# A change to a kernel

A Trainium2 kernel in raw Bass for eight cores. Each change is traced through the code before it is run; then its result is given, and at the end why.

## The inputs

From the reference program:

~~~python
kernel_name = 'mk_sandwich_d1_jaxref_4096_957ae6'
~~~

The reference program's inputs, by name, type and shape, before any split over the cores:

~~~text
L0_attn_u: float32 [4, 4096, 4096]
L0_attn_Lambda_ri: float32 [64, 2]
L0_attn_p_ri: float32 [64, 2]
L0_attn_q_ri: float32 [64, 2]
L0_attn_Vc_ri: float32 [64, 64, 2]
L0_attn_Ct_ri: float32 [1, 64, 2]
L0_attn_Bp: float32 [64, 1]
L0_attn_D: float32 [1]
L0_attn_log_step: float32 [1]
L0_ffn_gate_qweight: int32 [512, 11008]
L0_ffn_gate_scales: float32 [32, 11008]
L0_ffn_gate_qzeros: int32 [32, 1376]
L0_ffn_gate_g_idx: int32 [4096]
L0_ffn_up_qweight: int32 [512, 11008]
L0_ffn_up_scales: float32 [32, 11008]
L0_ffn_up_qzeros: int32 [32, 1376]
L0_ffn_up_g_idx: int32 [4096]
L0_ffn_down_qweight: int32 [1376, 4096]
L0_ffn_down_scales: float32 [86, 4096]
L0_ffn_down_qzeros: int32 [86, 512]
L0_ffn_down_g_idx: int32 [11008]
~~~

## The kernel

This version passes the check below. Parts that the changes do not touch are left out, as marked.

~~~python
import numpy as np
import ml_dtypes
import concourse.bass as bass
import concourse.mybir as mybir
from concourse.bass_utils import run_bass_kernel_spmd
F32 = mybir.dt.float32
BF16 = mybir.dt.bfloat16
U16 = mybir.dt.uint16
AF = mybir.ActivationFunctionType
ALU = mybir.AluOpType
P = 128
D = 4096
TOK = 2048
NT = TOK // P
INTER = 11008
NCH = INTER // P
EPS = 1e-5
NPL = 4
NG = 8
NBANK = 5
GB = [5, 6, 3, 4]
UB = [0, 1, 2, 7]
XSB = 7
NGRP = 22
RING = 4
NMG = 8
NKB = 11
TGW = 16384
UNITS = [(mg, kb) for mg in range(NMG) for kb in range(NKB)]
REM = [(0, 0), (2, 0), (0, 1), (2, 1), (1, 0), (1, 1)]
def inter_order():
    out = []
    for c in range(NCH):
        p = np.arange(P)
        if c < 80:
            kb, r = divmod(c, 8)
            s, h = divmod(r, 2)
            out.append(1024 * kb + 8 * p + 4 * h + s)
        else:
            third, nib = REM[c - 80]
            out.append(10240 + 2 * (128 * third + p) + nib)
    return np.concatenate(out)
def build_program():
    nc = bass.Bass("TRN2", target_bir_lowering=False)
    def dram_in(name, shape, dt):
        return nc.dram_tensor(name, list(shape), dt, kind="ExternalInput")
# ... lines 47 to 57 left out
    zq_h = {m: dram_in("zq" + m, [P, 736], U16) for m in "gu"}
    qd_h = dram_in("qwd", [NMG, NKB, P, 1024], U16)
    sd_h = dram_in("scd", [NCH, D], F32)
    zqd_h = dram_in("zqd", [P, 688], U16)
# ... lines 62 to 64 left out
    out_h = nc.dram_tensor("out", [TOK, D], F32, kind="ExternalOutput")
    x1_h = nc.dram_tensor("x1_scr", [TOK, D], F32, kind="Internal")
    kpad_h = nc.dram_tensor("kpad_scr", [4224], BF16, kind="Internal")
    zc_h = {m: nc.dram_tensor("zc_" + m, [NCH, D], U16, kind="Internal") for m in "gu"}
    zcd_h = nc.dram_tensor("zc_d", [NCH, D], U16, kind="Internal")
    hs_h = nc.dram_tensor("h_scr", [4, P, NCH, 512], BF16, kind="Internal")
    wd_h = nc.dram_tensor("wd_scr", [NMG, P, NCH, 512], BF16, kind="Internal")
    base = (nc.sbuf_base + 31) // 32 * 32
    top = nc.sbuf_top
    def sba(name, shape, dt, at):
        nbytes = int(np.prod(shape[1:])) * mybir.dt.size(dt)
        assert at % 32 == 0 and base + at + nbytes <= top, (name, at, nbytes)
        return nc.alloc_sbuf_tensor_at(name, list(shape), dt, offset=base + at)
    def run(start, end):
        cur = [start]
        def place(name, shape, dt):
            at = (cur[0] + 31) // 32 * 32
            cur[0] = at + int(np.prod(shape[1:])) * mybir.dt.size(dt)
            assert cur[0] <= end, (name, cur[0], end)
            return sba(name, shape, dt, at)
        return place
    XT = 4096
    R0 = XT + 131072
    keep = run(0, XT)
    ident = keep("ident", [P, P], BF16)
    ssm = keep("ssm_s", [P, 12], F32)
# ... lines 91 to 98 left out
    st4 = [keep(f"st4_{i}", [P, 48], F32) for i in range(4)]
    xt = sba("xt", [P, 65536], BF16, XT)
    xps = xt[:].ap[0][0]
    def xt_ap(col, dims):
        return bass.AP(xt[:].tensor, xt[:].offset + col, [[xps, P]] + dims)
    def ubf(c):
        return xt[:, 3 * TGW + c * 512 + 256:3 * TGW + c * 512 + 384]
    def uT(c):
        return xt[:, 3 * TGW + c * 512 + 384:3 * TGW + c * 512 + 512]
    pa = run(XT, XT + 32768)
    tan = pa("tan_s", [P, 2048], F32)
    dd = pa("dd", [P, 2048], F32)
    den = pa("den", [P, 2048], F32)
    rr = pa("rr", [P, 2048], F32)
    pz = run(XT + 32768, XT + 65536)
    zs = {m: pz("zs" + m, [P, 736], U16) for m in "gu"}
    zu = {m: pz("zu" + m, [P, 2752], U16) for m in "gu"}
    zsd = pz("zsd", [P, 688], U16)
    zud = pz("zud", [P, 2752], U16)
    pb = run(XT + 65536, XT + 98304)
    dr = pb("dr", [P, 2048], F32)
    tab128 = pb("tab128_s", [P, 544], F32)
    tab32 = pb("tab32_s", [32, 608], F32)
    vct = pb("vct_s", [64, 256], F32)
    bp = pb("bp_s", [64, 1], F32)
    kk = pb("kk", [P, 256], F32)
    step = pb("step", [P, 1], F32)
    sig = pb("sig", [P, 1], F32)
    nsig = pb("nsig", [P, 1], F32)
    lam = pb("lam", [P, 2], F32)
    l2 = pb("l2", [P, 1], F32)
    sc1 = pb("sc1", [P, 1], F32)
    pr4 = [pb(f"pr{i}", [P, 4], F32) for i in range(4)]
    vab = pb("vab", [P, 8], F32)
    vr2 = pb("vr2", [P, 16], F32)
    vd2 = pb("vd2", [P, 16], F32)
    w1 = pb("w1", [P, 32], F32)
    ta = [pb(f"ta{i}", [P, 32], F32) for i in range(8)]
    nn = pb("nn", [P, 32], F32)
    rn = pb("rn", [P, 32], F32)
    kr = pb("kr", [P, 32], F32)
    ki = pb("ki", [P, 32], F32)
    aa = [pb(f"aa{i}", [P, 32], F32) for i in range(2)]
    m12 = pb("m12", [32, 512], F32)
    ktb = pb("ktb", [32, P], BF16)
    toep = sba("toep", [P, D], BF16, R0)
    xb = [sba(f"xb{i}", [P, D], F32, R0 + 8192 + 16384 * i) for i in range(3)]
    xr = [sba(f"xr{i}", [P, 1024], F32, R0 + 57344 + 4096 * i) for i in range(2)]
    x1n = sba("x1n", [P, D], BF16, R0 + 65536)
    p0 = run(R0, R0 + 8192)
    silu = [p0(f"silu{i}", [P, 512], F32) for i in range(4)]
    p1 = run(R0 + 24576, R0 + 40960)
    p2 = run(R0 + 40960, R0 + 57344)
    p3 = run(R0 + 8192, R0 + 24576)
    wt = {"g": p1("wt_g", [P, D], BF16), "u": p2("wt_u", [P, D], BF16)}
    qw = {"g": [p1("qw_g0", [P, 1024], U16), p3("qw_g1", [P, 1024], U16)],
          "u": [p2("qw_u0", [P, 1024], U16), p3("qw_u1", [P, 1024], U16)]}
    sc = {"g": [p1("sc_g0", [P, 512], F32), p3("sc_g1", [P, 512], F32)],
          "u": [p2("sc_u0", [P, 512], F32), p3("sc_u1", [P, 512], F32)]}
    zz = {"g": [p1("zz_g0", [P, 512], U16), p3("zz_g1", [P, 512], U16)],
          "u": [p1("zz_u0", [P, 512], U16), p3("zz_u1", [P, 512], U16)]}
    t16 = [p1("t16a", [P, 1024], U16), sba("t16b", [P, 1024], U16, R0 + 73728)]
    hT = p3("hT", [P, TOK], BF16)
    qd = p3("qd", [P, 1024], U16)
    p4 = run(R0 + 55296, R0 + 65536)
    sd = p4("sd", [P, 1536], F32)
    zd = p4("zd", [P, 1536], U16)
    wdo = sba("wdo", [P, D], BF16, R0 + 65536)
    hb = sba("hb", [P, NCH * 512], BF16, XT)
    orow = [sba(f"orow{i}", [P, D], F32, at) for i, at in
            enumerate([XT + 88064, XT + 104448, R0 + 8192, R0 + 24576])]
    xrow = [sba("xrow0", [P, D], F32, R0 + 40960), sba("xrow1", [P, D], F32, XT + 120832)]
    ring = [sba(f"ring{i}", [P, 2048], BF16, R0 + 57344 + 4096 * i) for i in range(RING)]
    pbank = [nc.psum_tensor(f"pb{i}", [P, 512], F32).__enter__() for i in range(8)]
    def pbf(i):
        return pbank[i][:].bitcast(BF16)
    def colap(t, off, dims, rows=P):
        a = t[:]
        return bass.AP(a.tensor, a.offset + off, [[a.ap[0][0], rows]] + dims)
    def twice(t, n):
        return colap(t, 0, [[0, 2], [1, n]])
    sems = {}
    for nm in ["d_par", "d_tan", "d_tab", "d_id", "d_z", "d_zst", "d_kp", "d_toep",
               "d_x00", "d_x01", "d_x10", "d_x11", "d_x20", "d_x21",
               "d_xr0", "d_xr1", "d_x1s0", "d_x1s1",
               "d_g0", "d_g1", "d_u0", "d_u1", "d_wl", "d_wst", "d_hst",
               "d_hl0", "d_hl1", "d_hl2", "d_hl3",
               "d_r0", "d_r1", "d_r2", "d_r3", "d_xw0", "d_xw1",
               "d_o0", "d_o1", "d_o2", "d_o3",
               "p_a", "p_u", "p_conv", "p_xs", "p_g", "p_up", "p_d",
               "v_seq", "v_a", "v_vec", "v_rec", "v_z", "v_s1", "v_y", "v_s2", "v_x1", "v_s3",
               "v_wg", "v_wu", "v_wd", "v_h", "v_s4", "v_f",
               "a_seq", "a_a", "a_s1", "a_un", "a_uT", "a_r2", "a_nbx", "a_x1n", "a_xt",
               "a_silu", "a_ev", "a_f"]:
        sems[nm] = nc.alloc_semaphore(name=nm)
    for q in range(NGRP):
        sems[f"d_h{q}"] = nc.alloc_semaphore(name=f"d_h{q}")
    S = type("S", (), sems)
    d_x = [[S.d_x00, S.d_x01], [S.d_x10, S.d_x11], [S.d_x20, S.d_x21]]
    d_xr = [S.d_xr0, S.d_xr1]
    d_x1s = [S.d_x1s0, S.d_x1s1]
    d_w = {"g": [S.d_g0, S.d_g1], "u": [S.d_u0, S.d_u1]}
    d_hl = [S.d_hl0, S.d_hl1, S.d_hl2, S.d_hl3]
    d_r = [S.d_r0, S.d_r1, S.d_r2, S.d_r3]
    d_xw = [S.d_xw0, S.d_xw1]
    d_o = [S.d_o0, S.d_o1, S.d_o2, S.d_o3]
    d_h = [sems[f"d_h{q}"] for q in range(NGRP)]
    v_w = {"g": S.v_wg, "u": S.v_wu}
    p_c = {"g": S.p_g, "u": S.p_up}
    seen = {}
    def W(eng, tag, sem, val):
        if val <= 0 or seen.get((tag, sem.name), 0) >= val:
            return
        seen[(tag, sem.name)] = val
        eng.wait_ge(sem, val)
    def n_g(t, g):
        return NG * t + NG - g
    def tg_outer(m, i):
        return (m == "g" and i == 0) or (m == "u" and i == NCH - 1)
    def n_plane(m, i, s):
        if s == NPL - 1:
            return 7 * i + 7
        return 7 * i + (4 + s if tg_outer(m, i) else 1 + s)
    def n_bank(m, i, tg):
        if tg_outer(m, i) and tg < 3:
            return 7 * i + tg + 1
        return 7 * i + 4 + tg
    def n_wgrp(M, q):
        return 25 * M + (25 if q == NGRP - 1 else q + 1)
    def n_obank(M, tt):
        return 25 * M + 22 + tt
    def extra(i):
        return 1 <= i <= 6
    def units_by(i):
        return min(len(UNITS), i + 1 + min(i, 6))
    blk = nc.Block().__enter__()
    @blk.sync
    def _(sy):
        sy.dma_start(out=ssm[:], in_=sp_h.ap()).then_inc(S.d_par, 16)
        sy.dma_start(out=vct[:], in_=vct_h.ap()).then_inc(S.d_par, 16)
        sy.dma_start(out=bp[:], in_=bp_h.ap()).then_inc(S.d_par, 16)
        for h in range(2):
            sy.dma_start(out=tan[64 * h:64 * h + 64, :],
                         in_=bass.AP(tan_h, 2048 * h, [[0, 64], [1, 2048]])
                         ).then_inc(S.d_tan, 16)
        sy.dma_start(out=tab128[:], in_=tab128_h.ap()).then_inc(S.d_tab, 16)
        sy.dma_start(out=tab32[:], in_=tab32_h.ap()).then_inc(S.d_tab, 16)
        sy.dma_start(out=ident[:], in_=idb_h.ap()).then_inc(S.d_id, 16)
        sy.dma_start(out=bass.AP(kpad_h, 0, [[P, 1], [1, P]]),
                     in_=zero_h.ap()).then_inc(S.d_kp, 16)
        def load_x(t):
            for h in range(2):
                sy.dma_start(out=xb[t % 3][:, 2048 * h:2048 * h + 2048],
                             in_=bass.AP(x_h, t * P * D + 2048 * h, [[D, P], [1, 2048]])
                             ).then_inc(d_x[t % 3][h], 16)
        load_x(0)
# ... lines 255 to 258 left out
        sy.wait_ge(S.v_a, 6)
        sy.dma_start(out=bass.AP(kpad_h, P, [[P, 32], [1, P]]),
                     in_=ktb[:]).then_inc(S.d_kp, 16)
        sy.wait_ge(S.d_kp, 32)
        sy.dma_start(out=toep[:], in_=bass.AP(kpad_h, 1, [[1, P], [1, D]])
                     ).then_inc(S.d_toep, 16)
        load_x(2)
        def load_xr(t, q):
            W(sy, "sy", S.v_x1, 4 * t + q - 1)
            sy.dma_start(out=xr[q % 2][:],
                         in_=bass.AP(x_h, t * P * D + 1024 * q, [[D, P], [1, 1024]])
                         ).then_inc(d_xr[q % 2], 16)
        def store_x1(t, h):
            sy.wait_ge(S.v_x1, 4 * t + 2 * h + 2)
            sy.dma_start(out=bass.AP(x1_h, t * P * D + 2048 * h, [[D, P], [1, 2048]]),
                         in_=xb[t % 3][:, 2048 * h:2048 * h + 2048]
                         ).then_inc(d_x1s[h], 16)
        def load_w(m, i):
            W(sy, "sy", v_w[m], NPL * (i - 1))
            ds = d_w[m][i % 2]
            sy.dma_start(out=qw[m][i % 2][:],
                         in_=bass.AP(qw_h[m], i * P * 1024, [[1024, P], [1, 1024]])
                         ).then_inc(ds, 16)
            sy.dma_start(out=sc[m][i % 2][:],
                         in_=bass.AP(sc_h[m], i * D, [[512, 8], [0, 16], [1, 512]])
                         ).then_inc(ds, 16)
            sy.dma_start(out=zz[m][i % 2][:],
                         in_=bass.AP(zc_h[m], i * D, [[512, 8], [0, 16], [1, 512]])
                         ).then_inc(ds, 16)
        load_xr(0, 0)
        load_xr(0, 1)
        sy.wait_ge(S.v_z, 3)
        for m in "gu":
            sy.dma_start(out=bass.AP(zc_h[m], 0, [[32, P], [D, NCH], [1, 32]]),
                         in_=zu[m][:]).then_inc(S.d_zst, 16)
        sy.dma_start(out=bass.AP(zcd_h, 0, [[2752, P], [1, 2752]]),
                     in_=zud[:]).then_inc(S.d_zst, 16)
        for m_ in range(NT):
# ... lines 297 to 322 left out
        def load_unit(u):
            mg, kb = UNITS[u]
            sy.dma_start(out=qd[:], in_=bass.AP(qd_h, (mg * NKB + kb) * P * 1024,
                                                [[1024, P], [1, 1024]])
                         ).then_inc(S.d_wl, 16)
            if kb < 10:
                at = 8 * kb * D + 512 * mg
                sy.dma_start(out=sd[:, 0:512],
                             in_=bass.AP(sd_h, at, [[D, 8], [0, 16], [1, 512]])
                             ).then_inc(S.d_wl, 16)
                sy.dma_start(out=zd[:, 0:512],
                             in_=bass.AP(zcd_h, at, [[D, 8], [0, 16], [1, 512]])
                             ).then_inc(S.d_wl, 16)
                return
            for k, third in enumerate((0, 2, 1)):
                at = (80 + 2 * third) * D + 512 * mg
                sy.dma_start(out=sd[:, 512 * k:512 * k + 512],
                             in_=bass.AP(sd_h, at, [[D, 2], [0, 64], [1, 512]])
                             ).then_inc(S.d_wl, 16)
                sy.dma_start(out=zd[:, 512 * k:512 * k + 512],
                             in_=bass.AP(zcd_h, at, [[D, 2], [0, 64], [1, 512]])
                             ).then_inc(S.d_wl, 16)
        def store_unit(u):
            mg, kb = UNITS[u]
            n = 8 if kb < 10 else 6
            sy.wait_ge(S.v_wd, NPL * (u + 1))
            sy.dma_start(out=bass.AP(wd_h, mg * P * NCH * 512 + 8 * kb * 512,
                                     [[NCH * 512, P], [1, 512 * n]]),
                         in_=wdo[:, 0:512 * n]).then_inc(S.d_wst, 16)
        def store_h(i):
            sy.wait_ge(S.v_h, 4 * i + 4)
            sy.dma_start(out=bass.AP(hs_h, 512 * i, [[NCH * 512, P], [P * NCH * 512, 4], [1, 512]]),
                         in_=hT[:].rearrange("p (a b) -> p a b", a=4)).then_inc(S.d_hst, 16)
        def load_ring(n):
            M, q = divmod(n, NGRP)
            if n >= RING:
                W(sy, "sy", S.p_d, n_wgrp((n - RING) // NGRP, (n - RING) % NGRP))
            wide = min(4, NCH - 4 * q) * 512
            sy.dma_start(out=ring[n % RING][:, 0:wide],
                         in_=bass.AP(wd_h, (M % NMG) * P * NCH * 512 + q * 2048,
                                     [[NCH * 512, P], [1, wide]])
                         ).then_inc(d_r[n % RING], 16)
        def load_h(b, q):
            wide = min(4, NCH - 4 * q) * 512
            sy.dma_start(out=hb[:, q * 2048:q * 2048 + wide],
                         in_=bass.AP(hs_h, b * P * NCH * 512 + q * 2048,
                                     [[NCH * 512, P], [1, wide]])
                         ).then_inc(d_h[q], 16)
        load_unit(0)
        done = 0
        for i in range(NCH):
            if i + 1 < NCH:
                load_w("g", i + 1)
                load_w("u", i + 1)
            if i > 0:
                store_h(i - 1)
            for u in range(done, units_by(i)):
                store_unit(u)
                if u + 1 < len(UNITS):
                    load_unit(u + 1)
            done = units_by(i)
            if i == NCH - 3:
                sy.wait_ge(S.d_wst, 16 * len(UNITS))
                for n in range(RING):
                    load_ring(n)
        sy.wait_ge(S.d_hst, 16 * (NCH - 1))
        for q in range(NGRP):
            W(sy, "sy", S.p_up, n_bank("u", NCH - 1, q // 8))
            if q == NGRP - 1:
                for tg in range(4):
                    sy.wait_ge(S.v_h, 4 * (NCH - 1) + tg + 1)
                    sy.dma_start(out=bass.AP(hs_h, tg * P * NCH * 512 + 512 * (NCH - 1),
                                             [[NCH * 512, P], [1, 512]]),
                                 in_=hT[:, 512 * tg:512 * tg + 512]).then_inc(d_hl[tg], 16)
                sy.wait_ge(d_hl[0], 16)
            load_h(0, q)
        for tg in range(1, 4):
            sy.wait_ge(d_hl[tg], 16)
        for n in range(RING, 4 * NMG * NGRP):
            load_ring(n)
            b, k = divmod(n - RING, NMG * NGRP)
            if k >= 7 * NGRP and b < 3:
                load_h(b + 1, k - 7 * NGRP)
    @blk.gpsimd
    def _(g):
        for h in range(2):
            g.wait_ge(d_x1s[h], 16 * NT)
        g.wait_ge(S.p_up, 7 * NCH)
        g.wait_ge(S.v_h, 4 * NCH)
        g.wait_ge(S.d_wst, 16 * len(UNITS))
        def load_xrow(j):
            g.dma_start(out=xrow[j % 2][:], in_=bass.AP(x1_h, j * P * D, [[D, P], [1, D]])
                        ).then_inc(d_xw[j % 2], 16)
        load_xrow(0)
        load_xrow(1)
        for j in range(NT):
            for h in range(2):
                g.wait_ge(S.v_f, 2 * j + h + 1)
                g.dma_start(out=bass.AP(out_h, j * P * D + 2048 * h, [[D, P], [1, 2048]]),
                            in_=orow[j % 4][:, 2048 * h:2048 * h + 2048]
                            ).then_inc(d_o[j % 4], 16)
            if j + 2 < NT:
                load_xrow(j + 2)
        for tt in range(4):
            g.wait_ge(d_o[tt], 128)
    @blk.scalar
    def _(sc_):
        seq = 0
        sc_.wait_ge(S.d_par, 48)
        sc_.activation(out=step[:], in_=ssm[:, 10:11], func=AF.Exp).then_inc(S.a_a, 1)
        for p in range(4):
            sc_.wait_ge(S.v_a, 2)
            sc_.activation(out=den[:, 512 * p:512 * p + 512], in_=dd[:, 512 * p:512 * p + 512],
                           func=AF.Square).then_inc(S.a_a, 1)
        def norm_u(t):
            nonlocal seq
            sc_.wait_ge(S.v_s1, t + 1)
            sc_.activation(out=r1[:, t:t + 1], in_=mv1[:, 2 * t + 1:2 * t + 2], func=AF.Ln,
                           bias=eps_t[:, 0:1]).then_inc(S.a_seq, 1)
            seq += 1
            sc_.wait_ge(S.a_seq, seq)
            sc_.activation(out=r1[:, t:t + 1], in_=r1[:, t:t + 1], func=AF.Exp,
                           scale=-0.5).then_inc(S.a_seq, 1)
            seq += 1
            sc_.wait_ge(S.a_seq, seq)
            sc_.mul(b1[:, t:t + 1], nm1[:, t:t + 1], r1[:, t:t + 1]).then_inc(S.a_seq, 1)
            seq += 1
            sc_.mul(s1[:, t:t + 1], ssm[:, 11:12], r1[:, t:t + 1]).then_inc(S.a_s1, 1)
            sc_.wait_ge(S.a_seq, seq)
            W(sc_, "a", S.p_u, NG * t)
            for h in (1, 0):
                sc_.activation(out=xt_ap(3 * TGW + 383 + 8192 * h, [[512, 16], [-1, 128]]),
                               in_=xb[t % 3][:, 2048 * h:2048 * h + 2048].rearrange(
                                   "p (a b) -> p a b", a=16),
                               func=AF.Identity, scale=r1[:, t:t + 1],
                               bias=b1[:, t:t + 1]).then_inc(S.a_un, 1)
        def copy_u(t, g):
            W(sc_, "a", S.p_u, n_g(t, g))
            if t > 0:
                W(sc_, "a", S.p_conv, n_g(t - 1, g))
            sc_.activation(out=xt_ap(3 * TGW + 4 * g * 512 + 384, [[512, 4], [1, 128]]),
                           in_=pbf(5 + g % 2)[:, 0:512].rearrange("p (a b) -> p a b", a=4),
                           func=AF.Identity).then_inc(S.a_uT, 1)
        def copy_x(t, s):
            sc_.wait_ge(S.p_xs, 4 * t + s + 1)
            W(sc_, "a", S.d_zst, 48)
            if t == NT - 2:
                W(sc_, "a", S.p_u, NG * NT)
            if t == NT - 1:
                W(sc_, "a", S.p_conv, NG * NT)
            sc_.activation(out=xt_ap((t // 4) * TGW + 8 * s * 512 + (t % 4) * 128,
                                     [[512, 8], [1, 128]]),
                           in_=pbf(XSB).rearrange("p (a b) -> p a b", a=8),
                           func=AF.Identity).then_inc(S.a_xt, 1)
        def scale_y(t):
            nonlocal seq
            sc_.wait_ge(S.v_s2, t + 1)
            sc_.activation(out=r2[:, t:t + 1], in_=mv2[:, 2 * t + 1:2 * t + 2], func=AF.Ln,
                           bias=eps_t[:, 0:1]).then_inc(S.a_seq, 1)
            seq += 1
            sc_.wait_ge(S.a_seq, seq)
            sc_.activation(out=r2[:, t:t + 1], in_=r2[:, t:t + 1], func=AF.Exp,
                           scale=-0.5).then_inc(S.a_r2, 1)
            sc_.wait_ge(S.a_r2, t + 1)
            sc_.mul(nbx[:, t:t + 1], nm2[:, t:t + 1], r2[:, t:t + 1]).then_inc(S.a_nbx, 1)
# ... lines 488 to 506 left out
                               bias=b3[:, t:t + 1]).then_inc(S.a_x1n, 1)
        norm_u(0)
        for g in range(NG - 1, -1, -1):
            copy_u(0, g)
        for t in range(NT + 1):
            if t >= 1:
                scale_y(t - 1)
            if t + 1 < NT:
                norm_u(t + 1)
            if t >= 1:
                norm_x1(t - 1)
            more = t + 1 < NT
            if more:
                copy_u(t + 1, 7)
                copy_u(t + 1, 6)
                copy_u(t + 1, 5)
                copy_u(t + 1, 4)
            if t >= 1:
                copy_x(t - 1, 0)
            if more:
                copy_u(t + 1, 3)
            if t >= 1:
                copy_x(t - 1, 1)
            if more:
                copy_u(t + 1, 2)
            if t >= 1:
                copy_x(t - 1, 2)
            if more:
                copy_u(t + 1, 1)
            if t >= 1:
                copy_x(t - 1, 3)
            if more:
                copy_u(t + 1, 0)
        for i in range(NCH):
            for tg in range(4):
                sc_.wait_ge(S.p_g, n_bank("g", i, tg))
                W(sc_, "a", S.v_h, 4 * (i - 1) + tg + 1)
                sc_.activation(out=silu[tg][:], in_=pbank[GB[tg]][:],
                               func=AF.Silu).then_inc(S.a_silu, 1)
        for b in range(4):
            for mg in range(NMG):
                M = b * NMG + mg
                banks = GB if M % 2 == 0 else UB
                for tt in range(4):
                    sc_.wait_ge(S.p_d, n_obank(M, tt))
                    if M == 0:
                        W(sc_, "a", S.p_up, 7 * NCH)
                        for tg in range(4):
                            W(sc_, "a", d_hl[tg], 16)
                    if mg == 0:
                        W(sc_, "a", d_o[tt], 32 * b)
                    sc_.activation(out=orow[tt][:, 512 * mg:512 * mg + 512],
                                   in_=pbank[banks[tt]][:],
                                   func=AF.Identity).then_inc(S.a_ev, 1)
            for tt in range(4):
                j = 4 * b + tt
                sc_.wait_ge(S.v_s4, j + 1)
                sc_.activation(out=r4[:, j:j + 1], in_=mv4[:, 2 * j + 1:2 * j + 2], func=AF.Ln,
                               bias=eps_t[:, 0:1]).then_inc(S.a_seq, 1)
                seq += 1
                sc_.wait_ge(S.a_seq, seq)
                sc_.activation(out=r4[:, j:j + 1], in_=r4[:, j:j + 1], func=AF.Exp,
                               scale=-0.5).then_inc(S.a_seq, 1)
                seq += 1
                sc_.wait_ge(S.a_seq, seq)
                W(sc_, "a", S.a_nbx, j + 1)
                sc_.activation(out=c4[:, j:j + 1], in_=nm4[:, j:j + 1], func=AF.Identity,
                               scale=r4[:, j:j + 1], bias=nbx[:, j:j + 1]).then_inc(S.a_seq, 1)
                seq += 1
                sc_.wait_ge(S.a_seq, seq)
                for h in range(2):
                    half = orow[tt][:, 2048 * h:2048 * h + 2048]
                    sc_.activation(out=half, in_=half, func=AF.Identity,
                                   scale=r4[:, j:j + 1], bias=c4[:, j:j + 1]).then_inc(S.a_f, 1)
    @blk.vector
    def _(v):
        seq = 0
        def self_tick(inst):
            nonlocal seq
            inst.then_inc(S.v_seq, 1)
            seq += 1
        self_tick(v.memset(eps_t[:], EPS))
        self_tick(v.memset(vr2[:], 0.0))
        self_tick(v.memset(vd2[:], 0.0))
        v.wait_ge(S.a_a, 1)
        self_tick(v.tensor_scalar(out=sig[:], in0=step[:], scalar1=0.5, scalar2=None, op0=ALU.mult))
        self_tick(v.tensor_scalar(out=nsig[:], in0=step[:], scalar1=-0.5, scalar2=None, op0=ALU.mult))
        v.wait_ge(S.v_seq, seq)
        v.tensor_scalar(out=lam[:], in0=ssm[:, 0:2], scalar1=sig[:, 0:1], scalar2=None,
                        op0=ALU.mult).then_inc(S.v_a, 1)
        v.wait_ge(S.d_tan, 32)
        v.wait_ge(S.v_a, 1)
        v.tensor_scalar(out=dd[:], in0=tan[:], scalar1=lam[:, 1:2], scalar2=None,
                        op0=ALU.subtract).then_inc(S.v_a, 1)
        self_tick(v.tensor_tensor(out=l2[:], in0=lam[:, 0:1], in1=lam[:, 0:1], op=ALU.mult))
        self_tick(v.tensor_tensor(out=sc1[:], in0=lam[:, 0:1], in1=nsig[:], op=ALU.mult))
        v.wait_ge(S.p_a, 1)
        self_tick(v.tensor_copy(out=ssm[:, 6:8], in_=pbank[1][:, 0:2]))
        l_re = colap(ssm, 2, [[2, 2], [0, 2]])
        l_im = colap(ssm, 3, [[2, 2], [0, 2]])
# ... lines 607 to 609 left out
        def p22(i):
            return colap(pr4[i], 0, [[2, 2], [1, 2]])
# ... lines 612 to 630 left out
        def stats_x(t):
            for h in range(2):
                v.wait_ge(d_x[t % 3][h], 16 * (t // 3 + 1))
                for k in range(4 * h, 4 * h + 4):
                    self_tick(v.bn_stats(out=st1[t % 2][:, 6 * k:6 * k + 6],
                                         in_=xb[t % 3][:, 512 * k:512 * k + 512]))
            v.wait_ge(S.v_seq, seq)
            self_tick(v.bn_aggr(out=mv1[:, 2 * t:2 * t + 2], in_=st1[t % 2][:]))
            v.wait_ge(S.v_seq, seq)
            v.tensor_scalar(out=nm1[:, t:t + 1], in0=mv1[:, 2 * t:2 * t + 1], scalar1=-1.0,
                            scalar2=None, op0=ALU.mult).then_inc(S.v_s1, 1)
# ... lines 642 to 655 left out
        def kc(k):
            return colap(kk, k, [[8, 32]])
# ... lines 658 to 727 left out
        def stats_y(t):
            v.wait_ge(S.v_seq, seq)
            self_tick(v.bn_aggr(out=mv2[:, 2 * t:2 * t + 2], in_=st2[t % 2][:]))
            v.wait_ge(S.v_seq, seq)
            v.tensor_scalar(out=nm2[:, t:t + 1], in0=mv2[:, 2 * t:2 * t + 1], scalar1=-1.0,
                            scalar2=None, op0=ALU.mult).then_inc(S.v_s2, 1)
# ... lines 734 to 749 left out
        def take_y(t):
            v.wait_ge(S.a_s1, t + 1)
            v.wait_ge(S.a_un, 2 * t + 2)
            for g in range(NG - 1, -1, -1):
                n = n_g(t, g)
                cut = xb[t % 3][:, 512 * g:512 * g + 512]
                v.wait_ge(S.p_conv, n)
                v.scalar_tensor_tensor(out=cut, in0=cut, scalar=s1[:, t:t + 1],
                                       in1=pbank[(n - 1) % NBANK][:],
                                       op0=ALU.mult, op1=ALU.add).then_inc(S.v_y, 1)
                v.wait_ge(S.v_y, n)
                self_tick(v.bn_stats(out=st2[t % 2][:, 6 * g:6 * g + 6], in_=cut))
        done_at = (None, 0)
        def unpack_pair(src, s0):
            sem, val = done_at
            for k in range(2):
                if sem is not None:
                    v.wait_ge(sem, val + k)
                self_tick(v.tensor_scalar(out=t16[k][:], in0=src[:], scalar1=4 * (s0 + k),
                                          scalar2=15, op0=ALU.logical_shift_right,
                                          op1=ALU.bitwise_and))
        def pair(t, n=512):
            return t[:, 0:2 * n].rearrange("p (a b) -> p a b", a=2)
# ... lines 773 to 793 left out
        def deq_unit(u):
            nonlocal done_at
            mg, kb = UNITS[u]
            v.wait_ge(S.d_wl, sum(48 if UNITS[x][1] < 10 else 112 for x in range(u + 1)))
            W(v, "v", S.d_wst, 16 * u)
            W(v, "v", S.p_xs, 4 * NT)
            for s0 in (0, 2):
                unpack_pair(qd, s0)
                one = kb == 10 and s0 == 2
                for k in range(2):
                    v.wait_ge(S.v_seq, seq - 1)
                    t_in, t_out = t16[k], t16[k].bitcast(BF16)
                    if one:
                        self_tick(v.tensor_tensor(out=t_out[:, 0:512], in0=t_in[:, 0:512],
                                                  in1=zd[:, 1024:1536], op=ALU.subtract))
                    else:
                        self_tick(v.tensor_tensor(out=pair(t_out), in0=pair(t_in),
                                                  in1=pair(zd) if kb == 10 else twice(zd, 512),
                                                  op=ALU.subtract))
                for k in range(2):
                    v.wait_ge(S.v_seq, seq - 1 + k)
                    t_in = t16[k].bitcast(BF16)
                    if one:
                        at = 2048 + 512 * k
                        v.tensor_tensor(out=wdo[:, at:at + 512], in0=t_in[:, 0:512],
                                        in1=sd[:, 1024:1536], op=ALU.mult).then_inc(S.v_wd, 1)
                    else:
                        at = 1024 * (s0 + k)
                        v.tensor_tensor(
                            out=wdo[:, at:at + 1024].rearrange("p (a b) -> p a b", a=2),
                            in0=pair(t_in), in1=pair(sd) if kb == 10 else twice(sd, 512),
                            op=ALU.mult).then_inc(S.v_wd, 1)
                done_at = (S.v_wd, NPL * u + s0 + 1)
        def make_h(i):
            if i > 0:
                v.wait_ge(S.d_hst, 16 * i)
            for tg in range(4):
                v.wait_ge(S.a_silu, 4 * i + tg + 1)
                v.wait_ge(S.p_up, n_bank("u", i, tg))
                v.tensor_tensor(out=hT[:, 512 * tg:512 * tg + 512], in0=silu[tg][:],
                                in1=pbank[UB[tg]][:], op=ALU.mult).then_inc(S.v_h, 1)
        for t in range(NT + 1):
            if t >= 1:
                stats_y(t - 1)
            if t + 1 < NT:
                stats_x(t + 1)
            if t == 0:
                unpack_z()
            if t >= 1:
                make_x1(t - 1)
            if t == NT - 1:
                deq("g", 0)
            if t < NT:
                take_y(t)
        deq("u", 0)
        done = 0
        for i in range(NCH):
            if i > 0:
                deq("g", i)
                make_h(i - 1)
                deq("u", i)
            for u in range(done, units_by(i)):
                deq_unit(u)
            done = units_by(i)
        make_h(NCH - 1)
        for b in range(4):
            for mg in range(NMG):
                M = b * NMG + mg
                for tt in range(4):
                    v.wait_ge(S.a_ev, 4 * M + tt + 1)
                    self_tick(v.bn_stats(out=st4[tt][:, 6 * mg:6 * mg + 6],
                                         in_=orow[tt][:, 512 * mg:512 * mg + 512]))
            for tt in range(4):
                j = 4 * b + tt
                v.wait_ge(S.v_seq, seq)
                self_tick(v.bn_aggr(out=mv4[:, 2 * j:2 * j + 2], in_=st4[tt][:]))
                v.wait_ge(S.v_seq, seq)
                v.tensor_scalar(out=nm4[:, j:j + 1], in0=mv4[:, 2 * j:2 * j + 1], scalar1=-1.0,
                                scalar2=None, op0=ALU.mult).then_inc(S.v_s4, 1)
            for tt in range(4):
                j = 4 * b + tt
                v.wait_ge(d_xw[j % 2], 16 * (j // 2 + 1))
                for h in range(2):
                    half = orow[tt][:, 2048 * h:2048 * h + 2048]
                    v.wait_ge(S.a_f, 2 * j + h + 1)
                    v.tensor_tensor(out=half, in0=half,
                                    in1=xrow[j % 2][:, 2048 * h:2048 * h + 2048],
                                    op=ALU.add).then_inc(S.v_f, 1)
    @blk.tensor
    def _(te):
        te.wait_ge(S.d_par, 48)
        te.matmul(pbank[1][:, 0:1], vct[:, 0:P], bp[:], start=True, stop=True)
        te.matmul(pbank[1][:, 1:2], vct[:, P:2 * P], bp[:], start=True,
                  stop=True).then_inc(S.p_a, 1)
        te.wait_ge(S.v_vec, 2)
        for p in range(4):
            te.wait_ge(S.v_rec, p + 1)
            for l0 in range(4 * p, 4 * p + 4):
                o = pbank[0][:, 16 * l0:16 * l0 + 16]
                te.matmul(o, rr[:, P * l0:P * l0 + P], vr2[:], start=True, stop=False)
                inst = te.matmul(o, dr[:, P * l0:P * l0 + P], vd2[:], start=False, stop=True)
        inst.then_inc(S.p_a, 1)
        te.wait_ge(S.d_tab, 32)
        te.wait_ge(S.v_a, 4)
        te.matmul(pbank[2][0:32, 0:256], aa[0][:], tab128[:, 32:288], start=True, stop=False)
        te.matmul(pbank[2][0:32, 0:256], aa[1][:], tab128[:, 288:544], start=False,
                  stop=True).then_inc(S.p_a, 1)
        te.wait_ge(S.v_a, 5)
        for k, gk in enumerate((0, 1, 2, 2)):
            inst = te.matmul(pbank[3][0:32, 0:P], tab32[:, 32 * gk:32 * gk + 32],
                             m12[:, P * k:P * k + P], start=(k == 0), stop=(k == 3))
        inst.then_inc(S.p_a, 1)
        te.wait_ge(S.d_id, 16)
        def turn_u(t, g):
            W(te, "p", S.a_un, 2 * t + (1 if g >= 4 else 2))
            W(te, "p", S.a_uT, n_g(t, g) - 2)
            for k in range(4):
                inst = te.transpose(pbf(5 + g % 2)[:, P * k:P * k + P], ubf(4 * g + k), ident[:])
            inst.then_inc(S.p_u, 1)
        def turn_x(t, s):
            W(te, "p", S.a_x1n, 2 * t + 2)
            W(te, "p", S.a_xt, 4 * t + s)
            for k in range(8):
                h, bb = divmod(k, 4)
                at = 1024 * bb + 4 * h + s
                inst = te.transpose(pbf(XSB)[:, P * k:P * k + P], x1n[:, at:at + 1017:8], ident[:])
            inst.then_inc(S.p_xs, 1)
        def conv(t, g):
            n = n_g(t, g)
            bank = pbank[(n - 1) % NBANK]
            W(te, "p", S.v_y, n - NBANK)
            for c in range(4 * g - 1, -1, -1):
                W(te, "p", S.a_uT, n_g(t, c // 4))
                te.matmul(bank[:], uT(c), toep[:, P * (4 * g - c):P * (4 * g - c) + 512],
                          start=(c == 4 * g - 1), stop=False)
            for k in range(4):
                W(te, "p", S.a_uT, n_g(t, g))
                inst = te.matmul(bank[:, P * k:512], uT(4 * g + k), toep[:, 0:512 - P * k],
                                 start=(g == 0 and k == 0), stop=(k == 3))
            inst.then_inc(S.p_conv, 1)
        for g in range(NG - 1, -1, -1):
            turn_u(0, g)
        te.wait_ge(S.d_toep, 16)
        for t in range(NT):
# ... lines 938 to 948 left out
            for g in (3, 2, 1, 0):
                conv(t, g)
                if more and g > 0:
                    turn_u(t + 1, g + 1)
                if t >= 1 and g > 0:
                    turn_x(t - 1, 3 - g)
            if more:
# ... lines 956 to 960 left out
        def mm(m, i, s, c, tg):
            bank = pbank[(GB if m == "g" else UB)[tg]]
            return te.matmul(bank[:], wt[m][:, P * c:P * c + P],
                             xt[:, TGW * tg + 512 * c:TGW * tg + 512 * c + 512],
                             start=(c == 0), stop=(c == 31))
        def product(m, i):
            free, gone = (S.a_silu, 4 * (i - 1)) if m == "g" else (S.v_h, 4 * (i - 1))
            for c in range(32):
                W(te, "p", v_w[m], NPL * i + c // 8 + 1)
                for tg in range(4):
                    if c == 0 and i > 0:
                        W(te, "p", free, gone + tg + 1)
                    inst = mm(m, i, c // 8, c, tg)
                    if c == 31 or (c % 8 == 7 and tg == 3):
                        inst.then_inc(p_c[m], 1)
        def product_by_bank(m, i, tg):
            if i > 0:
                W(te, "p", S.a_silu if m == "g" else S.v_h, 4 * (i - 1) + tg + 1)
            for c in range(32):
                W(te, "p", v_w[m], NPL * i + c // 8 + 1)
                inst = mm(m, i, c // 8, c, tg)
                if c == 31 or (c % 8 == 7 and tg == 3):
                    inst.then_inc(p_c[m], 1)
        te.wait_ge(S.v_y, NG * NT)
# ... lines 985 to 999 left out
        for b in range(4):
            for mg in range(NMG):
                M = b * NMG + mg
                banks = GB if M % 2 == 0 else UB
                for q in range(NGRP):
                    te.wait_ge(d_r[n % RING], 16 * (n // RING + 1))
                    if mg == 0:
                        te.wait_ge(d_h[q], 16 * (b + 1))
                    cs = range(4 * q, min(4 * q + 4, NCH))
                    for c in cs:
                        for tt in range(4):
                            if c == 0:
                                if M == 0:
                                    W(te, "p", S.a_silu, 4 * NCH)
                                elif M == 1:
                                    W(te, "p", S.v_h, 4 * NCH)
                                else:
                                    W(te, "p", S.a_ev, 4 * (M - 2) + tt + 1)
                            inst = te.matmul(
                                pbank[banks[tt]][:],
                                hb[:, 512 * c + P * tt:512 * c + P * tt + P],
                                ring[n % RING][:, 512 * (c % 4):512 * (c % 4) + 512],
                                start=(c == 0), stop=(c == NCH - 1))
                            if c == NCH - 1 or (c == cs[-1] and tt == 3):
                                inst.then_inc(S.p_d, 1)
                    n += 1
    blk.__exit__(None, None, None)
    return nc
def tables():
    k = np.arange(2048)
    l0p, l1 = np.divmod(k, 128)
    tan = np.zeros((2, 2048), np.float64)
    for h in range(2):
# ... lines 1033 to 1050 left out
_NC_CACHE = {}
def layout_gate(qweight, scales, qzeros, order):
    q = np.ascontiguousarray(qweight[:, order]).view(np.uint16)
    q = q.reshape(4, P, NCH, P, 2).transpose(2, 1, 4, 0, 3)
    s = scales[:, order].reshape(4, 8, NCH, P).transpose(2, 1, 0, 3)
    main = np.ascontiguousarray(qzeros[:, 0:1280]).view(np.uint16)
    main = main.reshape(4, 8, 10, 4, 32, 2).transpose(1, 0, 3, 2, 5, 4).reshape(P, 20, 32)
    tail = np.ascontiguousarray(qzeros[:, 1280:1376]).view(np.uint8)
    tail = tail.reshape(4, 8, 3, 4, 32).transpose(1, 0, 3, 2, 4).reshape(P, 3, 32)
    tail = tail[:, [0, 2, 1], :].astype(np.uint16)
    z = np.concatenate([main, tail], axis=1)
    return (np.ascontiguousarray(q).reshape(NCH, P, 1024),
            np.ascontiguousarray(s).reshape(NCH, D), np.ascontiguousarray(z).reshape(P, 736))
def layout_down(qweight, qzeros):
    main = np.ascontiguousarray(qweight[0:1280]).view(np.uint16)
    main = main.reshape(10, P, NMG, 512, 2).transpose(2, 0, 1, 4, 3)
    tail = np.ascontiguousarray(qweight[1280:1376]).view(np.uint8).reshape(96, D, 4)
    tail = np.ascontiguousarray(tail.transpose(0, 2, 1)).reshape(3, P, NMG, 512)
    low = np.ascontiguousarray(np.stack([tail[0], tail[1]], axis=-1)).view(np.uint16)[..., 0]
    high = tail[2].astype(np.uint16)
    tail = np.stack([low, high], axis=2).transpose(1, 0, 2, 3)[:, None]
    q = np.concatenate([main, tail], axis=1)
    z = np.ascontiguousarray(qzeros).view(np.uint16)
    return np.ascontiguousarray(q).reshape(NMG, NKB, P, 1024), z.reshape(P, 688)
def kernel(**inputs):
    n = 8
# ... lines 1077 to 1081 left out
    def arr(name, dt, shape):
        return np.ascontiguousarray(np.asarray(inputs[name]).reshape(shape), dt)
# ... lines 1084 to 1116 left out
~~~

## The check

Each version is built for the chip and then run in the instruction-level simulator with its race detector on. The run must end, and the outputs must be finite and agree with the reference within bounds. A version can fail by a data race, a semaphore race, a deadlock, NaN or inf, wrong values, a read of memory that it has not written, or a refusal by the build. The simulator fills memory that was never written with NaN and refuses most reads of bytes that still belong to an earlier tile.

## Change 1, to the kernel above

~~~diff
--- before.py
+++ after.py
@@ -168,6 +168,7 @@
     orow = [sba(f"orow{i}", [P, D], F32, at) for i, at in
             enumerate([XT + 88064, XT + 104448, R0 + 8192, R0 + 24576])]
     xrow = [sba("xrow0", [P, D], F32, R0 + 40960), sba("xrow1", [P, D], F32, XT + 120832)]
+    xlast = [sba(f"xlast{i}", [P, D], F32, XT + 16384 * i) for i in range(2)]
     ring = [sba(f"ring{i}", [P, 2048], BF16, R0 + 57344 + 4096 * i) for i in range(RING)]
     pbank = [nc.psum_tensor(f"pb{i}", [P, 512], F32).__enter__() for i in range(8)]
     def pbf(i):
@@ -183,8 +184,7 @@
                "d_xr0", "d_xr1", "d_x1s0", "d_x1s1",
                "d_g0", "d_g1", "d_u0", "d_u1", "d_wl", "d_wst", "d_hst",
                "d_hl0", "d_hl1", "d_hl2", "d_hl3",
-               "d_r0", "d_r1", "d_r2", "d_r3", "d_xw0", "d_xw1",
-               "d_o0", "d_o1", "d_o2", "d_o3",
+               "d_r0", "d_r1", "d_r2", "d_r3", "d_xw0", "d_xw1", "d_xe0", "d_xe1",
                "p_a", "p_u", "p_conv", "p_xs", "p_g", "p_up", "p_d",
                "v_seq", "v_a", "v_vec", "v_rec", "v_z", "v_s1", "v_y", "v_s2", "v_x1", "v_s3",
                "v_wg", "v_wu", "v_wd", "v_h", "v_s4", "v_f",
@@ -193,6 +193,9 @@
         sems[nm] = nc.alloc_semaphore(name=nm)
     for q in range(NGRP):
         sems[f"d_h{q}"] = nc.alloc_semaphore(name=f"d_h{q}")
+    for tt in range(4):
+        for q in range(4):
+            sems[f"d_o{tt}_{q}"] = nc.alloc_semaphore(name=f"d_o{tt}_{q}")
     S = type("S", (), sems)
     d_x = [[S.d_x00, S.d_x01], [S.d_x10, S.d_x11], [S.d_x20, S.d_x21]]
     d_xr = [S.d_xr0, S.d_xr1]
@@ -201,7 +204,8 @@
     d_hl = [S.d_hl0, S.d_hl1, S.d_hl2, S.d_hl3]
     d_r = [S.d_r0, S.d_r1, S.d_r2, S.d_r3]
     d_xw = [S.d_xw0, S.d_xw1]
-    d_o = [S.d_o0, S.d_o1, S.d_o2, S.d_o3]
+    d_xe = [S.d_xe0, S.d_xe1]
+    d_o = [[sems[f"d_o{tt}_{q}"] for q in range(4)] for tt in range(4)]
     d_h = [sems[f"d_h{q}"] for q in range(NGRP)]
     v_w = {"g": S.v_wg, "u": S.v_wu}
     p_c = {"g": S.p_g, "u": S.p_up}
@@ -398,11 +402,14 @@
             load_h(0, q)
         for tg in range(1, 4):
             sy.wait_ge(d_hl[tg], 16)
+        nh = 0
         for n in range(RING, 4 * NMG * NGRP):
             load_ring(n)
-            b, k = divmod(n - RING, NMG * NGRP)
-            if k >= 7 * NGRP and b < 3:
-                load_h(b + 1, k - 7 * NGRP)
+            b, k = divmod(n - RING + NGRP, NMG * NGRP)
+            if 1 <= b <= 3 and k <= 2 * NGRP:
+                while nh < min(NGRP * b, NGRP * (b - 1) + 2 * (k + 1) // 3):
+                    load_h(b, nh % NGRP)
+                    nh += 1
     @blk.gpsimd
     def _(g):
         for h in range(2):
@@ -413,18 +420,35 @@
         def load_xrow(j):
             g.dma_start(out=xrow[j % 2][:], in_=bass.AP(x1_h, j * P * D, [[D, P], [1, D]])
                         ).then_inc(d_xw[j % 2], 16)
+        def store_out(j, q):
+            g.wait_ge(S.v_f, 2 * j + q // 2 + 1)
+            g.dma_start(out=bass.AP(out_h, j * P * D + 1024 * q, [[D, P], [1, 1024]]),
+                        in_=orow[j % 4][:, 1024 * q:1024 * q + 1024]
+                        ).then_inc(d_o[j % 4][q], 16)
         load_xrow(0)
         load_xrow(1)
-        for j in range(NT):
-            for h in range(2):
-                g.wait_ge(S.v_f, 2 * j + h + 1)
-                g.dma_start(out=bass.AP(out_h, j * P * D + 2048 * h, [[D, P], [1, 2048]]),
-                            in_=orow[j % 4][:, 2048 * h:2048 * h + 2048]
-                            ).then_inc(d_o[j % 4], 16)
-            if j + 2 < NT:
-                load_xrow(j + 2)
+        for b in range(3):
+            for tt in range(2):
+                g.wait_ge(S.v_f, 2 * (4 * b + tt) + 2)
+                load_xrow(4 * b + tt + 2)
+            for q in range(4):
+                for tt in range(4):
+                    g.wait_ge(S.p_d, n_wgrp(NMG * (b + 1) + q, 3 + 4 * tt))
+                    store_out(4 * b + tt, q)
+                if q == 1:
+                    g.wait_ge(S.v_f, 2 * (4 * b + 3) + 2)
+                    load_xrow(4 * b + 4)
+                    load_xrow(4 * b + 5)
+        g.wait_ge(S.p_d, n_wgrp(4 * NMG - 1, 7))
+        for k in range(2):
+            g.dma_start(out=xlast[k][:], in_=bass.AP(x1_h, (14 + k) * P * D, [[D, P], [1, D]])
+                        ).then_inc(d_xe[k], 16)
         for tt in range(4):
-            g.wait_ge(d_o[tt], 128)
+            for q in range(4):
+                store_out(12 + tt, q)
+        for tt in range(4):
+            for q in range(4):
+                g.wait_ge(d_o[tt][q], 64)
     @blk.scalar
     def _(sc_):
         seq = 0
@@ -553,8 +577,8 @@
                         W(sc_, "a", S.p_up, 7 * NCH)
                         for tg in range(4):
                             W(sc_, "a", d_hl[tg], 16)
-                    if mg == 0:
-                        W(sc_, "a", d_o[tt], 32 * b)
+                    if mg % 2 == 0:
+                        W(sc_, "a", d_o[tt][mg // 2], 16 * b)
                     sc_.activation(out=orow[tt][:, 512 * mg:512 * mg + 512],
                                    in_=pbank[banks[tt]][:],
                                    func=AF.Identity).then_inc(S.a_ev, 1)
@@ -872,12 +896,17 @@
                                 scalar2=None, op0=ALU.mult).then_inc(S.v_s4, 1)
             for tt in range(4):
                 j = 4 * b + tt
-                v.wait_ge(d_xw[j % 2], 16 * (j // 2 + 1))
+                if j < 14:
+                    row = xrow[j % 2]
+                    v.wait_ge(d_xw[j % 2], 16 * (j // 2 + 1))
+                else:
+                    row = xlast[j - 14]
+                    v.wait_ge(d_xe[j - 14], 16)
                 for h in range(2):
                     half = orow[tt][:, 2048 * h:2048 * h + 2048]
                     v.wait_ge(S.a_f, 2 * j + h + 1)
                     v.tensor_tensor(out=half, in0=half,
-                                    in1=xrow[j % 2][:, 2048 * h:2048 * h + 2048],
+                                    in1=row[:, 2048 * h:2048 * h + 2048],
                                     op=ALU.add).then_inc(S.v_f, 1)
     @blk.tensor
     def _(te):
~~~

### Trace

1. The hunks, in order.
 - `xlast0/1`: two [128, 4096] F32 tiles at XT + 0 and XT + 16384, lying over `hb`.
 - The semaphore list drops `d_o0..3` and adds `d_xe0/1`; a loop adds sixteen `d_o{tt}_{q}`; `d_o` becomes a 4×4 list.
 - Sync queue: the `load_h` prefetch is paced by `nh` and by `k` shifted by NGRP.
 - GpSimd queue: quarter-row `store_out`, reordered `load_xrow`, stores gated on `p_d`, `xlast` loads, new final waits.
 - ScalarE: the `d_o` wait becomes one per quarter, at even `mg`.
 - VectorE: rows 14 and 15 are added from `xlast`.

2. Names and space. The named list now has 73 entries, plus 22 `d_h` and 16 `d_o`, which is 111, under the 256 semaphores that the Trainium skill gives a core, of which some are reserved. `xlast` ends at XT + 32768, far below `top`, and both offsets are multiples of 32. All uses of `d_o` are converted: store, ScalarE wait, final wait. This closes.

3. The `p_d` counts. PE increments at `c == cs[-1] and tt == 3` for q 0..20, and four times at c = 85. That gives 25 per M, so `n_wgrp(M, q)` = 25M + q + 1 means groups 0..q of M have completed. The increments sit on the matmuls, which complete in program order by the Trainium skill (TensorE).

4. `load_h` pacing: can it overwrite `hb` too early? `load_ring(n)` waits for group n-4. With g = n-4, `divmod(g + 22, 176)` gives b = 1, k = 0 at g = 154, which is M = 7, q = 0.
 - k = 0: 2*1//3 = 0 loads allowed.
 - k = 1: 4//3 = 1, so `load_h(1, 0)`, with groups 0 and 1 of M = 7 done.
 - k = 21: 44//3 = 14, so q up to 13, all 22 groups done.
 - k = 32: 66//3 = 22, so q = 21 goes out.
 The highest q is 2(k+1)//3 - 1, never above k, and M = 8b-1 is the last reader of the old block. `min(NGRP * b, ...)` stops it at 22. For b = 2 `nh` starts at 22, and `nh % NGRP` gives q = 0. For b = 3, g starts at 506 and k reaches 32 at n = 542, within the 704 loads. No overwrite.

5. Can the slower pacing starve PE? PE needs q of block b at k = 22 + q. The load of q leaves when 2(k+1)//3 reaches q+1: k = 1 for q = 0, k = 16 for q = 10, k = 32 for q = 21. These come before k = 22, 32 and 43. The trigger for q = 21 is completion of M = 8b, q = 10, which needs chunks 0..10, already issued. No cycle. Each `d_h[q]` gets 16 per block, and block b's load is issued only after PE's earlier wait on it was passed.

6. `xrow` reuse. Loads 0 and 1 come first. For b = 0: `v_f >= 2`, then row 2 into slot 0; `v_f >= 4`, then row 3 into slot 1; at q = 1, `v_f >= 8`, then rows 4 and 5. The slot's previous reader is finished each time: `v_f` 2j+2 covers both halves of row j. For b = 2 the last loads are rows 12 and 13. Parity 0 then holds rows 0, 2, ..., 12, seven loads, matching VectorE's 16*(12//2+1) = 112; parity 1 likewise for row 13. Rows 14 and 15 no longer use `d_xw`. The counts agree, and each increment follows VectorE's wait for the one before.

7. GpSimd against ScalarE: is there a cycle? Stores of block b, quarter q, wait for M = 8(b+1)+q, groups 3, 7, 11, 15. ScalarE in block b+1 needs quarter 0 at mg = 0, after M = 8(b+1) has finished a bank, hence past group 15. Quarter 1 is needed at mg = 2, released at M = 8(b+1)+1; quarter 3 at mg = 6, released at M = 8(b+1)+3.
 PE at M = 8(b+1)+3 waits only for `a_ev` of M-2, that is mg = 1, which needs quarter 0 alone. M = 8(b+1)+2 needs mg = 0, again quarter 0. Quarter 0's stores need M = 8(b+1), whose bank wait is on block b's mg = 6. The chain goes strictly downward.

8. The `v_f` waits inside that queue. Before the stores, `v_f` for rows 4b and 4b+1 needs rows loaded in the previous block's q = 1 step (or at the start). Row 4b+2 is loaded before VectorE's wait on it must be met. At q = 1 `v_f >= 2*(4b+3)+2` needs rows 4b+2 and 4b+3, both already issued. The ScalarE tail and VectorE tail of block b do not wait for stores of block b. No deadlock appears.

9. The `orow` quarters. `store_out` waits `2 * j + q // 2 + 1`: q = 0, 1 wait for half 0, q = 2, 3 for half 1, so the final add has landed. ScalarE writes columns 512*mg; mg = 2, 3 lie in 1024..2047, quarter 1. It waits 16*b at mg = 2 and mg = 3 follows on the same queue. Later in-place ScalarE and VectorE writes come after all eight evictions, so after all four quarter waits. The store increment for block b follows ScalarE's wait at 16*b, through `a_ev`, `a_f` and `v_f`. Each quarter semaphore receives four stores, which meets the final `64`.

10. Is `xlast` written over live `hb`? `xlast0` is bytes 0..16383, `hb` columns 0..8191, chunks 0..15; `xlast1` is chunks 16..31. Together they are q 0..7 exactly. The wait is `n_wgrp(4 * NMG - 1, 7)` = 775 + 8 = 783, so M = 31, the last reader, has finished q 0..7. The `load_h(3, 0..7)` writes were waited for by PE through `d_h[q]` at 64 before those matmuls, so they are ordered too. No fourth prefetch follows: the guard is `b <= 3` and `nh` stops at 66. Earlier tenants of XT preceded `hb` and its loads.

11. Reads of `xlast`. VectorE waits `d_xe[j - 14] >= 16`, one full DMA increment on a semaphore of its own, before `row[...]`. The Trainium skill says only the full 16 means the data landed; that is what is awaited. The DMA source `x1_h` rows 14 and 15 were stored before `g.wait_ge(d_x1s[h], 16 * NT)`. Both tensor operands start at partition 0 and are F32, so the add is legal and takes the right values.

12. The tail. The `xlast` loads are issued after block 2's stores, gated by M = 27, then by 783; neither depends on `v_f` of block 3. Then `store_out(12 + tt, q)` waits on `v_f` 25 to 32 in ascending order. The output columns 1024*q tile all 4096. The left-out parts are not altered by the diff.

13. Forecast. No fault was met. The riskiest new access is the `xlast` DMA over `hb`, closed by `g.wait_ge(S.p_d, n_wgrp(4 * NMG - 1, 7))`; next is the paced `load_h`, closed by the `2 * (k + 1) // 3` bound. The version should pass.

Verdict before the run: it passes the check (chance of passing: 93 in 100).

### Result

The version passed the check. It also gave the right result on a Trainium2 chip.

## Why change 1 passed

A near version failed with a data race:

~~~text
RaceCondition: Single-core race (core 0)
WRITE(xrow1_158) without proper synchronization with prior op READ(xrow1_158) which is DVE instruction #4270, but this WRITE is only synchronized with DVE instructions through #4269. The current op is SDMA packets on SWDGE queue 0 (qPoolDynamic) engines 0,1,2,3,4,5,6,7,8,9,10,11,12,13,14,15 (#13 on engine 0).
Prior Instruction I-15784 : DVE TensorTensor out=[dt.float32@orow3_156_set+2048:[[4096, 128], [1, 2048]]] in=[dt.float32@orow3_156_set+2048:[[4096, 128], [1, 2048]], dt.float32@xrow1_158_set+2048:[[4096, 128], [1, 2048]]] op=AluOpType.add  update:S[v_f]++1
[cut]
~~~

From that version to this one:

~~~diff
--- before.py
+++ after.py
@@ -437,4 +437,5 @@
                     store_out(4 * b + tt, q)
                 if q == 1:
+                    g.wait_ge(S.v_f, 2 * (4 * b + 3) + 2)
                     load_xrow(4 * b + 4)
                     load_xrow(4 * b + 5)
~~~

The easiest place to break was the refill of `xrow` in the middle of the GpSimd stores. The passing kernel before the change called `load_xrow(j + 2)` only after row j's second-half wait, `2 * j + h + 1` with h = 1. The change moves `load_xrow(4 * b + 5)` to after the quarter q = 1 stores.

Those stores wait `2 * j + q // 2 + 1`. For j = 4b+3 that is 8b+7, so only the first-half add of row 4b+3 is known done. `xrow1` is still read by the second-half add, which raises `v_f` to 8b+8. The line `g.wait_ge(S.v_f, 2 * (4 * b + 3) + 2)` waits for exactly that count.

The near version lacks that line. Its message names a read of `xrow1` from column 2048, written back to `orow3`: the second half of a row 4b+3. The write is ordered only through DVE #4269, likely the first-half add. #13, counted from 0, fits row 5 in block 0 (likely). Slot 0 was safe at 8b+7, because row 4b+2 ends at 8b+6.

The rule, from the Trainium skill's architecture page, is that engines synchronize only through semaphores; the message shows the detector enforcing it. The near version on a chip: not run.

The trace in hindsight. The forecast was right. Step 6 decided it, quoting `v_f >= 8` at q = 1 before rows 4 and 5; the last step ranked the `xlast` overwrite as riskiest, and no message bears on that.

False steps:
- Step 2: "73 entries" and "which is 111". The list has 72, and 72 + 22 + 16 = 110.
- Step 3: "`n_wgrp(M, q)` = 25M + q + 1" fails at q = 21, where it is 25M + 25.
- Step 5: "chunks 0..10". Groups 0..10 hold chunks 0..43.
- Step 7: "waits only for `a_ev` of M-2". PE also waits on `d_r[n % RING]`.

Step 11's `x1_h` stores and step 10's "Earlier tenants" rest partly on left-out lines. The pass settles the deadlock doubts of steps 5, 7 and 8 for this program.

To carry over. When a change moves a buffer refill to follow partial-row stores, compare the count those stores wait for with the count of the buffer's last reader; here 8b+7 against 8b+8, so the refill needs its own wait.
